# A change to a kernel

A Trainium2 kernel in Tile for eight cores. Each change is traced through the code before it is run; then its result is given, and at the end why.

## The inputs

From the reference program:

~~~python
kernel_name = 'mk_seq_postln_d1_jaxref_r8_e8b795'
~~~

The reference program's inputs, by name, type and shape, before any split over the cores:

~~~text
L0_attn_x: bfloat16 [4, 1024, 128]
L0_attn_Wqa: bfloat16 [128, 64]
L0_attn_Wqb: bfloat16 [64, 128]
L0_attn_Wkva: bfloat16 [128, 32]
L0_attn_Wkvb: bfloat16 [32, 64]
L0_attn_Wout: bfloat16 [128, 128]
L0_attn_bout: bfloat16 [128]
L0_ffn_Wqkv: bfloat16 [6, 128, 3072]
L0_ffn_q_scale: bfloat16 [6, 64]
L0_ffn_k_scale: bfloat16 [6, 64]
L0_ffn_Wo: bfloat16 [6, 1024, 128]
L0_ffn_ln_g: bfloat16 [6, 128]
L0_ffn_ln_b: bfloat16 [6, 128]
L0_ffn_W1: bfloat16 [6, 128, 682]
L0_ffn_b1: bfloat16 [6, 682]
L0_ffn_W2: bfloat16 [6, 341, 128]
L0_ffn_b2: bfloat16 [6, 128]
~~~

## The kernel

This version passes the check below.

~~~python
import numpy as np
import ml_dtypes
import concourse.bass as bass
from concourse import mybir
bf = mybir.dt.bfloat16
f32 = mybir.dt.float32
AF = mybir.ActivationFunctionType
ALU = mybir.AluOpType
AX = mybir.AxisListType
PSUM = bass.MemoryType.PSUM
NEG = -30000.0
DEPTH = 6
def input_shard_spec():
    return {
        "L0_attn_Wqb": (None, "hbm"),
        "L0_attn_Wkvb": (None, "hbm"),
        "L0_attn_Wout": ("hbm", None),
    }
def _bf(a):
    return np.ascontiguousarray(np.asarray(a, np.float32).astype(ml_dtypes.bfloat16))
def _tables():
    t = {}
    t["ident"] = _bf(np.eye(128))
    t["identf"] = np.eye(128).astype(np.float32)
    cen = np.eye(128) - 1.0 / 128
    t["cen"] = _bf(cen)
    t["cenf"] = cen.astype(np.float32)
    t["mean"] = _bf(np.full((128, 128), 1.0 / 128))
    j = np.arange(32)
    inv = 1.0 / 10000.0 ** (2 * j / 64.0)
    base = (2 * j + 0.4 * 64) / (1.4 * 64)
    def rot(theta, sc=1.0):
        m = np.zeros((128, 128))
        for hp in range(2):
            a = 64 * hp + j
            b = a + 32
            m[a, a] = np.cos(theta) * sc
            m[b, a] = -np.sin(theta) * sc
            m[b, b] = np.cos(theta) * sc
            m[a, b] = np.sin(theta) * sc
        return m
    R = np.zeros((128, 32, 128))
    for p in range(32):
        R[:, p, :] = rot(inv * p)
    t["R"] = _bf(R)
    t["M"] = _bf(rot(-32.0 * inv, base**2))
    p = np.arange(32)
    b4 = np.tile(base, 4)[:, None]
    t["sqk"] = np.stack([b4 ** (p / 16.0), b4 ** (-p / 16.0)], 1).astype(np.float32)
    jj, ii = np.meshgrid(np.arange(32), np.arange(32), indexing="ij")
    own = np.where(jj <= ii, 0.0, NEG)
    prv = np.where(jj >= ii, 0.0, NEG)
    col = np.concatenate([prv, own, prv, own], 0)
    m = np.concatenate([col, col], 1)
    m0 = m.copy()
    m0[0:32, 0:32] = NEG
    t["mask2"] = _bf(np.stack([m0, m]))
    kk, qq = np.meshgrid(np.arange(128), np.arange(128), indexing="ij")
    t["causal"] = _bf(np.where(kk <= qq, 0.0, NEG))
    hs = np.zeros((128, 2))
    hs[:64, 0] = 1
    hs[64:, 1] = 1
    t["hsel"] = hs.astype(np.float32)
    oh = np.zeros((6, 6, 256))
    for i in range(6):
        oh[i, i] = 1
    t["onehot"] = _bf(oh.reshape(6, 1536))
    invf = 1.0 / 10000.0 ** (np.arange(0, 8, 2) / 8.0)
    fr = np.outer(np.arange(1024), invf)
    c = np.zeros((80, 1024))
    s = np.zeros((80, 1024))
    for r in range(80):
        c[r] = np.cos(fr[:, (r % 8) // 2])
        s[r] = np.sin(fr[:, (r % 8) // 2])
    t["ropec"] = _bf(c)
    t["ropes"] = _bf(s)
    fl = np.zeros((4, 128, 2), np.float32)
    fl[1:, :, 0] = 1.0
    fl[0, :, 1] = NEG
    o = {"flag": fl, "R": t["R"], "onehot": t["onehot"]}
    o["rope"] = _bf(np.concatenate([c, s], 1))
    o["tb"] = np.ascontiguousarray(np.concatenate([t["ident"], t["causal"], t["cen"], t["M"], t["mask2"][1], t["mean"][:, :1], _bf(hs)], 1))
    o["tf"] = np.ascontiguousarray(
        np.concatenate([t["identf"], t["cenf"], t["sqk"].reshape(128, 64), t["hsel"]], 1).astype(np.float32)
    )
    return o
def kernel(tc, ins, outs):
    nc = tc.nc
    T = {k: nc.inline_tensor(v, name="tab_" + k) for k, v in _tables().items()}
    pid = nc.partition_id()
    seg = pid % 4
    quad = (pid // 4) * 2
    prev = (pid + 7) % 8
    X = ins["L0_attn_x"]
    out = outs[0]
    from contextlib import ExitStack
    with ExitStack() as st:
        cp = st.enter_context(tc.tile_pool(name="const", bufs=1))
        wp = st.enter_context(tc.tile_pool(name="work", bufs=2))
        sp = st.enter_context(tc.tile_pool(name="state", bufs=1))
        lp_ = st.enter_context(tc.tile_pool(name="layer", bufs=2))
        stage1 = ExitStack()
        pbig = stage1.enter_context(tc.tile_pool(name="pbig", bufs=3, space=PSUM))
        psml = stage1.enter_context(tc.tile_pool(name="psml", bufs=2, space=PSUM))
        pstr = []
        def bank(u, shape, dt=f32):
            if not pstr:
                return small(shape, dt)
            return pstr[u].tile(list(shape), dt, tag=f"ps{u}", name=f"ps{u}")
        def big(shape=(128, 1024), dt=f32):
            return pbig.tile(list(shape), dt, tag="big", name="big")
        def small(shape, dt=f32):
            return psml.tile(list(shape), dt, tag="small", name="small")
        def ctile(name, shape, dt=bf, src=None, eng=None):
            t = cp.tile(list(shape), dt, name=name)
            if src is not None:
                (eng or nc.sync).dma_start(out=t[:], in_=src)
            return t
        xB = wp.tile([128, 8, 128], bf, tag="VY", name="xB")
        nc.sync.dma_start(out=xB[:], in_=X[bass.ds(pid // 2, 1)].rearrange("o (c p) d -> p (o c) d", p=128))
        xg = wp.tile([128, 4, 128], bf, tag="PT2", name="xg", bufs=3)
        for j in range(2):
            nc.scalar.dma_start(
                out=xg[:, 2 * j : 2 * j + 2, :],
                in_=X.rearrange("b (g i p) d -> (b g) p i d", i=2, p=128)[bass.ds(pid + 8 * j, 1)].rearrange("o p i d -> p (o i) d"),
            )
        TBW = 128 * 4 + 64 + 1 + 2
        tb = ctile("tb", (128, TBW), src=T["tb"][:, :], eng=nc.scalar)
        ident, causal, cen, M = (tb[:, 128 * i : 128 * i + 128] for i in range(4))
        mask, meanc, hselb = tb[:, 512:576], tb[:, 576:577], tb[:, 577:579]
        WA = cp.tile([128, 96], bf, name="WA")
        nc.sync.dma_start(out=WA[:, 0:64], in_=ins["L0_attn_Wqa"][:, :])
        nc.scalar.dma_start(out=WA[:, 64:96], in_=ins["L0_attn_Wkva"][:, :])
        WB = cp.tile([96, 64], bf, name="WB")
        nc.sync.dma_start(out=WB[0:64, :], in_=ins["L0_attn_Wqb"][:, :])
        nc.scalar.dma_start(out=WB[64:96, 0:32], in_=ins["L0_attn_Wkvb"][:, :])
        rope = wp.tile([80, 2, 1024], bf, tag="aT", name="rope")
        nc.sync.dma_start(out=rope[:], in_=T["rope"].rearrange("p (a b) -> p a b", a=2))
        ropec, ropes = rope[:, 0, :], rope[:, 1, :]
        Wout = ctile("Wout", (64, 128), src=ins["L0_attn_Wout"][:, :], eng=nc.scalar)
        flag = cp.tile([128, 2], f32, name="flag")
        nc.sync.dma_start(out=flag[:], in_=T["flag"][bass.ds(seg, 1)].rearrange("o p f -> (o p) f"))
        prow = cp.tile([31, 128], bf, name="prow")
        nc.gpsimd.dma_start(out=prow[0:6, :], in_=ins["L0_ffn_ln_g"][:, :])
        nc.gpsimd.dma_start(out=prow[6:12, :], in_=ins["L0_ffn_ln_b"][:, :])
        nc.gpsimd.dma_start(out=prow[12:18, :], in_=ins["L0_ffn_b2"][:, :])
        for i, nm in ((18, "L0_ffn_q_scale"), (24, "L0_ffn_k_scale")):
            nc.gpsimd.dma_start(out=prow[i : i + 6, 0:64], in_=ins[nm][:, :])
            nc.gpsimd.dma_start(out=prow[i : i + 6, 64:128], in_=ins[nm][:, :])
        nc.gpsimd.dma_start(out=prow[30:31, :], in_=ins["L0_attn_bout"][:].unsqueeze(0))
        qsb = cp.tile([128, 12, 64], bf, name="qsb")
        nc.gpsimd.dma_start(out=qsb[:, 0:6, :], in_=ins["L0_ffn_q_scale"][:, :].unsqueeze(0).to_broadcast([128, 6, 64]))
        nc.gpsimd.dma_start(out=qsb[:, 6:12, :], in_=ins["L0_ffn_k_scale"][:, :].unsqueeze(0).to_broadcast([128, 6, 64]))
        tf = cp.tile([128, 322], f32, name="tf")
        identf, cenf, hsel = tf[:, 0:128], tf[:, 128:256], tf[:, 320:322]
        sqk = tf[:, 256:320].rearrange("p (a i) -> p a i", a=2)
        onehot = cp.tile([6, 1536], bf, name="onehot")
        mask0 = cp.tile([128, 64], bf, name="mask0")
        nc.vector.tensor_copy(mask0[:], mask)
        nc.vector.tensor_scalar(mask0[0:32, 0:32], mask[0:32, 0:32], flag[0:32, 1:2], None, ALU.add)
        Wl, Wol, W1l, W1g, W2l = {}, {}, {}, {}, {}
        b1r = cp.tile([6, DEPTH, 128], bf, name="b1r")
        nc.gpsimd.memset(b1r[:], 0.0)
        R = ctile("R", (128, 32, 128))
        def load_layer(l):
            w = lp_.tile([128, 3072], bf, tag="Wqkv", name="Wqkv")
            wo = lp_.tile([128, 8, 128], bf, tag="Wo", name="Wo")
            w1 = lp_.tile([128, 6, 128], bf, tag="W1", name="W1")
            w2 = lp_.tile([128, 3, 128], bf, tag="W2", name="W2")
            Wl[l], Wol[l], W1l[l], W2l[l] = w, wo, w1, w2
            W1g[l] = lp_.tile([128, 6, 128], bf, tag="W1g", name="W1g")
            wv = w1[:].rearrange("p (h i) c -> p h (i c)", h=2)
            nc.gpsimd.memset(wv[:, :, 341:384], 0.0)
            nc.gpsimd.memset(w2[64:128, 2, :], 0.0)
            nc.sync.dma_start(out=w[:], in_=ins["L0_ffn_Wqkv"][l])
            nc.sync.dma_start(out=wv[:, :, 0:341], in_=ins["L0_ffn_W1"][l].rearrange("p (h c) -> p h c", h=2))
            nc.sync.dma_start(out=wo[:], in_=ins["L0_ffn_Wo"][l].rearrange("(t p) d -> p t d", p=128))
            W2 = ins["L0_ffn_W2"][l]
            nc.sync.dma_start(out=w2[:, 0:2, :], in_=W2[0:256].rearrange("(i p) d -> p i d", p=128))
            nc.sync.dma_start(out=w2[0:85, 2, :], in_=W2[256:341])
        def late_loads():
            nc.gpsimd.dma_start(out=tf[:], in_=T["tf"][:, :])
            b1 = ins["L0_ffn_b1"]
            for hf in range(2):
                o = 341 * hf
                nc.gpsimd.dma_start(out=b1r[3 * hf : 3 * hf + 2, :, :], in_=b1[:, o : o + 256].rearrange("l (i c) -> i l c", i=2))
                nc.gpsimd.dma_start(out=b1r[3 * hf + 2 : 3 * hf + 3, :, 0:85], in_=b1[:, o + 256 : o + 341].unsqueeze(0))
            nc.gpsimd.dma_start(out=onehot[:], in_=T["onehot"][:, :])
            load_layer(0)
            nc.sync.dma_start(out=R[:], in_=T["R"][:, :, :])
            load_layer(1)
        recy = [sp.tile([128, 8, 4, 128], bf, name=f"recy{i}") for i in range(2)]
        rech = [[sp.tile([128, 8, 48], bf, name=f"rech{j}_{k}") for k in range(2)] for j in range(2)]
        reck = [[sp.tile([128, 8, 256], bf, name=f"reck{j}_{k}") for k in range(2)] for j in range(2)]
        recp = [[sp.tile([128, 8, 16], bf, name=f"recp{j}_{k}") for k in range(2)] for j in range(2)]
        recf = [sp.tile([128, 8, 128], bf, name=f"recf{k}") for k in range(4)]
        allrec = recy + recf + [r for g in (rech, reck, recp) for h in g for r in h]
        cc = st.enter_context(
            tc.collective(replica_groups=[list(range(8))], shared_outs=[r[:] for r in allrec], sems=42)
        )
        free_sems = list(cc.sems)
        def bcast(rec, src):
            sem = free_sems.pop()
            pat = "R p a f -> S p R a f" if len(rec.shape) == 4 else "R p f -> S p R f"
            cc.remote_dma_broadcast_einops(rec[:], src, remote_sem=sem, repeat=pat)
            cc.wait_inc(sem, 16, acquire=[rec[:]])
        WQ = cp.tile([96, 80], bf, name="WQ")
        WR = cp.tile([96, 80], bf, name="WR")
        nc.vector.memset(WQ[:], 0.0)
        nc.vector.memset(WR[:], 0.0)
        nc.vector.tensor_copy(WQ[0:64, 0:64], WB[0:64, :])
        wk = WB[64:96, 0:32].rearrange("p (g d v) -> p g d v", g=2, v=2)
        nc.vector.tensor_copy(WQ[64:96, 64:80].rearrange("p (g d) -> p g d", g=2), wk[:, :, :, 0])
        WV = cp.tile([96, 16], bf, name="WV")
        nc.vector.tensor_copy(WV[64:96, :].rearrange("p (g d) -> p g d", g=2), wk[:, :, :, 1])
        wq2 = WQ[:].rearrange("p (i two) -> p i two", two=2)
        wr2 = WR[:].rearrange("p (i two) -> p i two", two=2)
        nc.vector.tensor_scalar(wr2[:, :, 0], wq2[:, :, 1], -1.0, None, ALU.mult)
        nc.vector.tensor_copy(wr2[:, :, 1], wq2[:, :, 0])
        xT = cp.tile([128, 8, 128], bf, name="xT")
        xp = big((128, 8, 128), bf)
        for c in range(8):
            nc.tensor.transpose(xp[:, c, :], xB[:, c, :], ident)
        nc.vector.tensor_copy(xT[:], xp[:])
        xsegT = cp.tile([128, 4, 128], bf, name="xsegT")
        xgp = small((128, 4, 128), bf)
        for c in range(4):
            nc.tensor.transpose(xgp[:, c, :], xg[:, c, :], ident)
        nc.vector.tensor_copy(xsegT[:], xgp[:])
        xTf = xT[:].rearrange("p a b -> p (a b)")
        ap_ = big((96, 1024))
        for i in range(2):
            nc.tensor.matmul(ap_[:, 512 * i : 512 * i + 512], WA[:], xTf[:, 512 * i : 512 * i + 512], start=True, stop=True)
        AT = wp.tile([96, 1024], bf, tag="VY", name="AT")
        nc.scalar.activation(AT[:], ap_[:], AF.Copy)
        qkp = big((80, 1024))
        qkr = big((80, 1024))
        for i in range(2):
            nc.tensor.matmul(qkp[:, 512 * i : 512 * i + 512], WQ[:], AT[:, 512 * i : 512 * i + 512], start=True, stop=True)
            nc.tensor.matmul(qkr[:, 512 * i : 512 * i + 512], WR[:], AT[:, 512 * i : 512 * i + 512], start=True, stop=True)
        t1 = wp.tile([80, 1024], bf, tag="V", name="t1")
        t2 = wp.tile([80, 1024], bf, tag="VY", name="t2")
        qk = wp.tile([80, 1024], bf, tag="aT", name="qk")
        nc.vector.tensor_tensor(t1[:], qkp[:], ropec, ALU.mult)
        nc.vector.tensor_tensor(t2[:], qkr[:], ropes, ALU.mult)
        nc.vector.tensor_tensor(qk[:], t1[:], t2[:], ALU.add)
        KZ = wp.tile([64, 4, 1024], bf, tag="QK1", name="KZ")
        nc.gpsimd.memset(KZ[:], 0.0)
        for g in range(2):
            for a in range(4):
                r = 32 * g + 8 * a
                (nc.sync if a % 2 else nc.scalar).dma_start(out=KZ[r : r + 8, a, :], in_=qk[64 + 8 * g : 72 + 8 * g, :])
        Vx = cp.tile([128, 8, 2, 9], bf, name="Vx")
        nc.vector.memset(Vx[:], 1.0)
        vps = small((128, 8, 16))
        for c in range(8):
            nc.tensor.matmul(vps[:, c, :], AT[64:96, 128 * c : 128 * c + 128], WV[64:96, :], start=True, stop=True)
        nc.vector.tensor_copy(Vx[:, :, :, 0:8], vps[:].rearrange("p c (g d) -> p c g d", g=2))
        late_loads()
        ppsum = small((128, 31), bf)
        nc.tensor.transpose(ppsum[:], prow[:], ident[0:31, 0:31])
        pc = cp.tile([128, 31], f32, name="pc")
        nc.vector.tensor_copy(pc[:], ppsum[:])
        pcb = cp.tile([128, 31], bf, name="pcb")
        nc.vector.tensor_copy(pcb[:], ppsum[:])
        def clampsmall(t, n):
            m = wp.tile([128, 768], f32, tag="sq", name="clm", bufs=1)
            nc.vector.tensor_tensor(m[:, :n], t, t, ALU.mult)
            nc.vector.tensor_scalar(m[:, :n], m[:, :n], 1e-30, 1e-15, ALU.is_lt, ALU.mult)
            nc.vector.tensor_tensor(t, t, m[:, :n], ALU.add)
        clampsmall(pc[:, 18:30], 12)
        clampsmall(qsb[:].rearrange("p a b -> p (a b)"), 768)
        nw = cp.tile([128, 12], f32, name="nw")
        nc.vector.tensor_tensor(nw[:], pc[:, 18:30], pc[:, 18:30], ALU.mult)
        nc.vector.reciprocal(nw[:], nw[:])
        nsel = cp.tile([128, 12, 2], bf, name="nsel")
        for hp in range(2):
            nc.vector.tensor_scalar(nsel[:, :, hp], nw[:], hsel[:, hp : hp + 1], None, ALU.mult)
        mhalf = cp.tile([128, 128], f32, name="mhalf")
        nc.gpsimd.memset(mhalf[:], -0.5)
        ones = cp.tile([128, 64], bf, name="ones")
        nc.gpsimd.memset(ones[:], 1.0)
        biasT = cp.tile([6, DEPTH, 128], bf, name="biasT")
        def prep_layer(l):
            W = Wl[l]
            for i, o in ((l, 0), (6 + l, 1024)):
                v = W[:, o : o + 1024].rearrange("p (h d) -> p h d", d=64)
                nc.gpsimd.tensor_tensor(v, v, qsb[:, i, :].unsqueeze(1).to_broadcast([128, 16, 64]), ALU.mult)
            bp = bank(0, (128, 6))
            for i in range(6):
                nc.tensor.matmul(bp[:, i : i + 1], W1l[l][:, i, :], pcb[:, 6 + l : 7 + l], start=True, stop=True)
            bs = wp.tile([128, 6], bf, tag="bs", name="bs")
            nc.vector.tensor_copy(bs[:], bp[:])
            bt = bank(0, (6, 128), bf)
            nc.tensor.transpose(bt[:], bs[:], ident)
            nc.vector.tensor_tensor(biasT[:, l, :], bt[:], b1r[:, l, :], ALU.add)
            nc.gpsimd.tensor_scalar(
                W1g[l][:].rearrange("p a b -> p (a b)"), W1l[l][:].rearrange("p a b -> p (a b)"), pc[:, l : l + 1], None, ALU.mult
            )
        linv1 = sp.tile([128, 8, 8], f32, name="linv1")
        ymsg = [sp.tile([128, 4, 128], bf, name=f"ymsg{i}") for i in range(2)]
        for s in (1, 0):
            for hf in range(4):
                c = 2 * hf + s
                O = small((128, 8, 9))
                for kc in range(c + 1):
                    S = big((128, 2, 4, 128))
                    diag = kc == c
                    if diag:
                        for g in range(2):
                            nc.tensor.matmul(
                                S[:, g], ident, causal.unsqueeze(1).to_broadcast([128, 4, 128]),
                                start=True, stop=False, skip_group_check=True,
                            )
                    for a in range(4):
                        for g in range(2):
                            nc.tensor.matmul(
                                S[:, g, a, :], KZ[32 * g : 32 * g + 32, a, 128 * kc : 128 * kc + 128],
                                qk[32 * g : 32 * g + 32, 128 * c : 128 * c + 128],
                                start=not diag, stop=True, skip_group_check=True,
                            )
                    PT = wp.tile([128, 8, 128], bf, tag="PT2", name="PT1", bufs=3)
                    nc.scalar.activation(
                        PT[:].rearrange("p a b -> p (a b)"), S[:].rearrange("p g a b -> p (g a b)"), AF.Exp, scale=8.0**-0.5
                    )
                    for h in range(8):
                        nc.tensor.matmul(
                            O[:, h, :], PT[:, h, :], Vx[:, kc, h // 4, :],
                            start=(kc == 0 and h == 0), stop=(kc == c), skip_group_check=True,
                        )
                nc.vector.reciprocal(linv1[:, c, :], O[:, :, 8])
                at = wp.tile([128, 64], bf, tag="at1", name="at1")
                nc.vector.tensor_tensor(
                    at[:].rearrange("p (h d) -> p h d", d=8), O[:, :, 0:8],
                    linv1[:, c, :].unsqueeze(2).to_broadcast([128, 8, 8]), ALU.mult,
                )
                atp = small((64, 128), bf)
                nc.tensor.transpose(atp[:], at[:], ident)
                ats = wp.tile([64, 128], bf, tag="ats1", name="ats1")
                nc.vector.tensor_copy(ats[:], atp[:])
                yp = small((128, 128))
                nc.tensor.matmul(yp[:], Wout[:], ats[:], start=True, stop=True)
                nc.vector.tensor_copy(ymsg[s][:, hf, :], yp[:])
            bcast(recy[s], ymsg[s][:])
            if s == 1:
                prep_layer(0)
        stage1.close()
        for u in range(2):
            pstr.append(st.enter_context(tc.tile_pool(name=f"pstr{u}", bufs=4, space=PSUM)))
        def layernorm(u, out_ap, xc, m):
            n = 128 * m
            sq = wp.tile([128, 256], bf, tag="fsq", name="fsq")
            nc.scalar.activation(sq[:, :n], xc[:], AF.Square)
            xcs = wp.tile([128, 256], f32, tag="xcs", name="xcs")
            nc.scalar.activation(xcs[:, :n], xc[:], AF.Copy)
            yield 0.5
            vp = bank(u, (128, m))
            for i in range(m):
                nc.tensor.matmul(vp[:, i : i + 1], sq[:, 128 * i : 128 * i + 128], meanc, start=True, stop=True)
            yield 0.25
            v = wp.tile([128, 2], f32, tag="rv", name="rv")
            nc.vector.tensor_scalar(v[:, :m], vp[:], 1e-5, None, ALU.add)
            yield 0.25
            r = wp.tile([128, 2], f32, tag="rr", name="rr")
            nc.gpsimd.tensor_tensor(r[:, :m], v[:, :m], mhalf[:, 0:m], ALU.pow)
            yield 0.9
            rB = bank(u, (128, n))
            for i in range(m):
                nc.tensor.transpose(rB[:, 128 * i : 128 * i + 128], r[:, i : i + 1].to_broadcast([128, 128]), identf)
            yield 0.45
            nc.vector.tensor_tensor(out_ap, xcs[:, :n], rB[:], ALU.mult)
            yield 0.5
        x1 = [sp.tile([128, 256], f32, name=f"x1_{u}") for u in range(2)]
        def first_ln(j, i):
            y = wp.tile([128, 128], f32, tag="y1", name="y1")
            a, b = (
                recy[i][:, bass.ds(quad + 4 * j + k, 1), bass.ds(seg, 1), :].rearrange("p a b f -> p (a b f)") for k in range(2)
            )
            nc.vector.tensor_tensor(y[:], a, b, ALU.add)
            z = wp.tile([128, 128], f32, tag="z1", name="z1")
            nc.vector.scalar_tensor_tensor(z[:], y[:], pc[:, 30:31], xsegT[:, 2 * j + i, :], ALU.add, ALU.add)
            yield 0.6
            zc = bank(j, (128, 128))
            nc.tensor.matmul(zc[:], cenf, z[:], start=True, stop=True)
            yield 0.6
            yield from layernorm(j, x1[j][:, 128 * i : 128 * i + 128], zc, 1)
        def make_xs(xs, f):
            f(xs[64:128, 1:257], slice(64, 128))
            f(xs[0:64, 0:256], slice(0, 64))
        xs_cur = {}
        xs2 = {}
        xcur = list(x1)
        xms = {}
        I32 = mybir.dt.int32
        def nosync(ins, prev):
            tc.add_manual_dep(
                ins.ins, prev.ins.name,
                mybir.DependencyInfo(mybir.DependencyClass.NoSync, mybir.DependencyReason.DATA), reason="table order",
            )
        def layer_input(l, u, f):
            xs = wp.tile([128, 257], bf, tag=f"xsa{u}", name=f"xsa{u}", bufs=2)
            make_xs(xs, f)
            xs_cur[u] = xs
            nc.gpsimd.memset(xs[0:64, 256:257], 0.0)
            bcast(rech[u][l % 2], xs[:, 209:257])
        linv2 = sp.tile([128, DEPTH * 4, 16], bf, name="linv2")
        def rsqrt_norm(n2, n, w, rb):
            def tl(nm, dt):
                return wp.tile([n, w], dt, tag=nm, name=nm)
            x = tl("nv", f32)[:]
            nc.vector.tensor_scalar(x, n2, 1e-24, None, ALU.max)
            yield 0.28
            it = tl("it", I32)[:]
            nc.vector.tensor_scalar(it, x.bitcast(I32), 1, -1, ALU.logical_shift_right, ALU.bitwise_xor)
            yield 0.24
            iy = tl("iy", I32)[:]
            nc.vector.tensor_scalar(iy, it, 1.0, float(0x5F3759E0), ALU.mult, ALU.add)
            y = iy.bitcast(f32)
            hh, tt = tl("nh", f32)[:], tl("nt", f32)[:]
            yield 0.24
            nc.vector.tensor_tensor(hh, y, y, ALU.mult)
            yield 0.28
            nc.vector.tensor_tensor(hh, hh, x, ALU.mult)
            yield 0.28
            nc.vector.tensor_scalar(tt, hh, 0.375, -1.25, ALU.mult, ALU.add)
            yield 0.24
            nc.vector.tensor_tensor(tt, tt, hh, ALU.mult)
            yield 0.28
            nc.vector.scalar_tensor_tensor(rb[:], tt, 1.875, y, ALU.add, ALU.mult)
            yield 0.3
        def bcast_norm(u, rb, i0, n):
            rp = bank(u, (128, 8, n), bf)
            for t in range(8):
                for hp in range(2):
                    i1 = i0 + 2 * t + hp
                    nc.tensor.transpose(
                        rp[64 * hp : 64 * hp + 64, t, :], rb[:, i1 : i1 + 1].to_broadcast([n, 64]), ident[0:n, 0:n],
                        tile_position=(0, 64 * hp),
                    )
            return rp
        P = {}
        def proj(l, u):
            W, xs = Wl[l], xs_cur[u]
            qk1 = wp.tile([128, 2, 8, 256], bf, tag="QK1", name="QK1")
            sq = wp.tile([128, 2, 8, 256], bf, tag="sq", name="sq", bufs=1)
            V = wp.tile([128, 2, 1024], bf, tag="V", name="V")
            VY = wp.tile([128, 2, 1024], bf, tag="VY", name="VY")
            P["V", u], P["VY", u] = V, VY
            rbs = {}
            def qk_mm(c, k):
                ps = bank(u, (128, 4, 128))
                for t in range(4):
                    o = 1024 * (1 - k // 2) + 128 * (4 * (k % 2) + t)
                    nc.tensor.matmul(ps[:, t, :], W[:, o : o + 128], xs[:, 128 * c : 128 * c + 128], start=True, stop=True)
                return ps
            def qk_evac(c, k, ps):
                v = (slice(None), 1 - k // 2, slice(4 * (k % 2), 4 * (k % 2) + 4), slice(128 * c, 128 * c + 128))
                nc.scalar.activation(qk1[v], ps[:], AF.Copy)
                (nc.vector if k % 2 else nc.gpsimd).tensor_tensor(sq[v], qk1[v], qk1[v], ALU.mult)
            def v_mm(c, i):
                vp = bank(u, (128, 512))
                nc.tensor.matmul(
                    vp[:], xs[:, 128 * c : 128 * c + 128], W[:, 2048 + 512 * i : 2560 + 512 * i], start=True, stop=True
                )
                return vp
            def v_evac(c, i, vp):
                nc.scalar.activation(V[:, c, 512 * i : 512 * i + 512], vp[:], AF.Copy)
            def norms(c):
                n2 = bank(u, (128, 2, 16))
                for a in (1, 0):
                    for t in range(8):
                        nc.tensor.matmul(
                            n2[:, a, 2 * t : 2 * t + 2], sq[:, a, t, 128 * c : 128 * c + 128], nsel[:, 6 * a + l, :],
                            start=True, stop=True,
                        )
                return n2
            def scale(c, a):
                rp = bcast_norm(u, rbs[c], 16 * a, 128)
                yield 0.9
                v = qk1[:, a, :, 128 * c : 128 * c + 128]
                nc.vector.tensor_tensor(v, v, rp[:], ALU.mult)
            jobs = [(qk_mm, qk_evac, 1, k) for k in range(4)] + [(v_mm, v_evac, 1, k) for k in range(2)]
            jobs += [(qk_mm, qk_evac, 0, k) for k in range(4)] + [(v_mm, v_evac, 0, k) for k in range(2)]
            newton = {}
            def step(c):
                if c in newton:
                    return next(newton[c], None)
            last = None
            hx = wp.tile([128, 48], bf, tag="hx", name="hx")
            for n, (mm, ev, c, k) in enumerate(jobs):
                if n == 5:
                    nc.gpsimd.tensor_copy(hx[:], rech[u][l % 2][:, bass.ds(prev, 1), :].rearrange("p a f -> p (a f)"))
                    nc.gpsimd.tensor_scalar(xs[64:128, 0:1], hx[64:128, 47:48], flag[64:128, 0:1], None, ALU.mult)
                ps = mm(c, k)
                if n == 7:
                    n2 = norms(1)
                    rbs[1] = wp.tile([128, 32], bf, tag="rb", name="rb")
                    newton[1] = rsqrt_norm(n2[:].rearrange("p a h -> p (a h)"), 128, 32, rbs[1])
                yield 0.25
                if n >= 8:
                    step(1)
                if last:
                    last[0](*last[1:])
                yield 0.25
                if n >= 8:
                    step(1)
                last = (ev, c, k, ps)
            last[0](*last[1:])
            nc.sync.dma_start(out=VY[32:128, :, :], in_=V[0:96, :, :])
            nc.sync.dma_start(out=VY[0:32, 1, :], in_=V[96:128, 0, :])
            for d in newton[1]:
                yield d
            n2 = norms(0)
            yield 0.5
            rbs[0] = wp.tile([128, 32], bf, tag="rb", name="rb")
            newton[0] = rsqrt_norm(n2[:].rearrange("p a h -> p (a h)"), 128, 32, rbs[0])
            for a in (1, 0):
                for d in scale(1, a):
                    step(0)
                    yield 0.3
                    step(0)
                    yield 0.3
                    step(0)
                    yield 0.3
            for d in newton[0]:
                yield d
            for a in (1, 0):
                yield from scale(0, a)
            for i in range(2):
                vh = bank(u, (32, 512))
                nc.tensor.matmul(vh[:], hx[:, 15:47], W[:, 2048 + 512 * i : 2560 + 512 * i], start=True, stop=True)
                yield 0.35
                nc.scalar.activation(VY[0:32, 0, 512 * i : 512 * i + 512], vh[:], AF.Copy)
            KK = wp.tile([128, 64, 64], bf, tag="KK", name="KK")
            P["KK", u] = KK
            Q = wp.tile([128, 64, 32], bf, tag="Q", name="Q")
            P["Q", u] = Q
            src = qk1[:].rearrange("p a t (b i) -> p (a t b) i", i=32)
            KB = KK[:].rearrange("p (t b) i -> p t b i", b=8)
            kx = wp.tile([128, 8, 32], bf, tag="kx", name="kx")
            def rot_mm(g):
                ps = bank(u, (128, 4, 128))
                for i in range(4):
                    nc.tensor.matmul(ps[:, i, :], R[:, 4 * g + i, :], src[:, :, 4 * g + i], start=True, stop=True, skip_group_check=True)
                return ps
            def rot_evac(g, ps, a):
                dst = KK[:, :, 32 + 4 * g : 36 + 4 * g] if a else Q[:, :, 4 * g : 4 * g + 4]
                nc.vector.tensor_tensor(
                    dst, ps[:, :, 64 * a : 64 * a + 64].rearrange("p i m -> p m i"),
                    sqk[:, a, 4 * g : 4 * g + 4].unsqueeze(1).to_broadcast([128, 64, 4]), ALU.mult,
                )
            def m_mm(g):
                ps = bank(u, (128, 8, 8, 8))
                nc.tensor.matmul(
                    ps[:].rearrange("p t b i -> p (t b) i"), M, KK[:, :, 32 + 8 * g : 40 + 8 * g], start=True, stop=True
                )
                return ps
            def m_evac(g, ps):
                nc.scalar.activation(KB[:, :, 1:8, 8 * g : 8 * g + 8], ps[:, :, 0:7, :], AF.Copy)
                nc.scalar.activation(kx[:, :, 8 * g : 8 * g + 8], ps[:, :, 7, :], AF.Copy)
            pss = {0: rot_mm(0)}
            mps = {}
            for g in range(8):
                yield 0.3
                rot_evac(g, pss[g], 1)
                if g + 1 < 8:
                    pss[g + 1] = rot_mm(g + 1)
                if g % 2 == 0 and g:
                    mps[g // 2 - 1] = m_mm(g // 2 - 1)
                yield 0.35
                rot_evac(g, pss[g], 0)
                if g % 2 == 0 and g:
                    m_evac(g // 2 - 1, mps[g // 2 - 1])
            mps[3] = m_mm(3)
            yield 0.4
            m_evac(3, mps[3])
            bcast(reck[u][l % 2], kx[:].rearrange("p t i -> p (t i)"))
        def attn(l, u):
            x = xcur[u]
            Q, KK = P["Q", u], P["KK", u]
            aT = wp.tile([128, 8, 256], bf, tag="aT", name="aT")
            xs = wp.tile([128, 257], bf, tag=f"xsf{u}", name=f"xsf{u}", bufs=2)
            xm = wp.tile([128, 256], f32, tag=f"xm{u}", name="xm")
            xs2[u], xms[u] = xs, xm
            nc.gpsimd.memset(xs[0:64, 256:257], 0.0)
            for c in (1, 0):
                if c == 0:
                    nc.vector.tensor_copy(
                        KK[:].rearrange("p (t b) i -> p t b i", b=8)[:, :, 0, 0:32],
                        reck[u][l % 2][:, bass.ds(prev, 1), :].rearrange("p a (t i) -> p (a t) i", i=32),
                    )
                    yield 0.3
                mk = mask if c else mask0[:]
                PT = wp.tile([128, 2, 8, 2, 32], bf, tag="PT2", name="PT2", bufs=3)
                def s_mm(hp):
                    S = bank(u, (128, 8, 2, 32))
                    nc.tensor.matmul(
                        S[:].rearrange("p t r i -> p t (r i)"), ident, mk.unsqueeze(1).to_broadcast([128, 8, 64]),
                        start=True, stop=False, skip_group_check=True,
                    )
                    pr = slice(64 * hp, 64 * hp + 64)
                    for t in range(8):
                        for b in range(4):
                            rt, r = b // 2, b % 2
                            m = 8 * t + 4 * c + b
                            nc.tensor.matmul(
                                S[64 * rt : 64 * rt + 64, t, r, :], KK[pr, m, :], Q[pr, m, :],
                                start=False, stop=True, skip_group_check=True, tile_position=(64 * hp, 64 * rt),
                            )
                        if t % 4 == 3:
                            yield 0.5
                    nc.scalar.activation(
                        PT[:, hp].rearrange("p b c d -> p (b c d)"), S[:].rearrange("p b c d -> p (b c d)"), AF.Exp, scale=8.0
                    )
                yield from s_mm(0)
                yield from s_mm(1)
                yield 0.7
                V, VY = P["V", u][:, c, :], P["VY", u][:, c, :]
                lp = bank(u, (128, 16))
                for hp in range(2):
                    for tq in range(4):
                        nc.tensor.matmul(
                            lp[:, 8 * hp + 2 * tq : 8 * hp + 2 * tq + 2], PT[:, hp, 2 * tq : 2 * tq + 2].rearrange("p t r i -> p (t r i)"),
                            hselb, start=True, stop=True, skip_group_check=True,
                        )
                yield 0.25
                li = linv2[:, 4 * l + 2 * u + c, :]
                with nc.allow_low_precision(reason="softmax denominators feed a bf16 product"):
                    nc.vector.reciprocal(li, lp[:])
                osb = wp.tile([128, 2, 512], bf, tag="osb", name="osb")
                for rt in range(2):
                    O = bank(u, (128, 8, 2, 32))
                    rows = slice(64 * rt, 64 * rt + 64)
                    for t in range(8):
                        for r in range(2):
                            for hp in range(2):
                                vt = V if r else VY
                                h = 2 * t + hp
                                nc.tensor.matmul(
                                    O[64 * hp : 64 * hp + 64, t, r, :], vt[rows, 64 * h : 64 * h + 64], PT[rows, hp, t, r, :],
                                    start=True, stop=True, skip_group_check=True, tile_position=(64 * rt, 64 * hp),
                                )
                        if t % 4 == 3:
                            yield 0.5
                    nc.scalar.activation(osb[:, rt, :], O[:].rearrange("p b c d -> p (b c d)"), AF.Copy)
                lb = bank(u, (128, 2, 4, 128), bf)
                for rt in range(2):
                    for tq in range(4):
                        for hp in range(2):
                            i1 = 8 * hp + 2 * tq + rt
                            nc.tensor.transpose(
                                lb[64 * hp : 64 * hp + 64, rt, tq, :], li[:, i1 : i1 + 1].to_broadcast([128, 64]), ident,
                                tile_position=(0, 64 * hp),
                            )
                yield 0.6
                dst = aT[:, :, 128 * c : 128 * c + 128].rearrange("p t (rt f) -> p rt t f", rt=2)
                nc.vector.tensor_tensor(
                    dst, osb[:].rearrange("p rt (t f) -> p rt t f", t=8),
                    lb[:].rearrange("p rt q (t f) -> p rt (q t) f", f=64), ALU.mult,
                )
                yield 0.7
                cs = slice(128 * c, 128 * c + 128)
                yp = bank(u, (128, 128))
                for t in range(8):
                    nc.tensor.matmul(yp[:], Wol[l][:, t, :], aT[:, t, cs], start=(t == 0), stop=(t == 7))
                yield 0.7
                nc.vector.tensor_tensor(xs[64:128, 128 * c + 1 : 128 * c + 129], yp[64:128], x[64:128, cs], ALU.add)
                nc.vector.tensor_tensor(xs[0:64, cs], yp[0:64], x[0:64, cs], ALU.add)
                if c:
                    bcast(recp[u][l % 2], xs[:, 241:257])
                nc.vector.tensor_tensor(xm[:, cs], yp[:], x[:, cs], ALU.add)
        def ffn(l, u):
            xm, xs = xms[u], xs2[u]
            hsrc = recp[u][l % 2][64:128, bass.ds(prev, 1), 15:16].rearrange("p a f -> p (a f)")
            nc.gpsimd.tensor_scalar(xs[64:128, 0:1], hsrc, flag[64:128, 0:1], None, ALU.mult)
            yield 0.5
            xc = bank(u, (128, 256))
            nc.tensor.matmul(xc[:], cen, xs[:, 0:256], start=True, stop=True)
            yield 0.4
            xn = wp.tile([128, 256], bf, tag="xn", name="xn")
            yield from layernorm(u, xn[:], xc, 2)
            gl = wp.tile([128, 3, 256], bf, tag="gl", name="gl")
            hT = wp.tile([128, 3, 256], bf, tag="hT", name="hT")
            def hg_mm(g, w, ts):
                hg = bank(u, (128, 2, 256))
                o = 768 * g + 256 * ts.start
                nc.tensor.matmul(hg[:, 0:w, :], biasT[:, l, :], onehot[:, o : o + 256 * w], start=True, stop=False, skip_group_check=True)
                for i in range(w):
                    nc.tensor.matmul(hg[:, i, :], W1g[l][:, 3 * g + ts.start + i, :], xn[:], start=False, stop=True, skip_group_check=True)
                return hg
            for w, ts in ((2, slice(0, 2)), (1, slice(2, 3))):
                hg = hg_mm(1, w, ts)
                yield 0.3 + 0.2 * w
                ha = hg_mm(0, w, ts)
                nc.scalar.activation(gl[:, ts, :], hg[:, 0:w, :], AF.Gelu)
                yield 0.3 + 0.25 * w
                nc.vector.tensor_tensor(hT[:, ts, :], ha[:, 0:w, :], gl[:, ts, :], ALU.mult)
            yield 0.5
            fp = bank(u, (128, 256))
            for i in range(3):
                nc.tensor.matmul(fp[:], W2l[l][:, i, :], hT[:, i, :], start=(i == 0), stop=(i == 2))
            yield 0.6
            b2 = pc[:, 12 + l : 13 + l]
            if l + 1 < DEPTH:
                layer_input(
                    l + 1, u, lambda o, p: nc.vector.scalar_tensor_tensor(o, fp[p], b2[p], xm[p], ALU.add, ALU.add)
                )
            xo = wp.tile([128, 256], f32, tag=f"xo{u}", name="xo")
            nc.vector.scalar_tensor_tensor(xo[:], fp[:], b2, xm[:], ALU.add, ALU.add)
            xcur[u] = xo
            yield 0.8
            if l + 1 == DEPTH:
                for c in range(2):
                    final(u, 2 * u + c, xo[:, 128 * c : 128 * c + 128], x1[u][:, 128 * c : 128 * c + 128])
        def final(u, s, x, x0):
            z = wp.tile([128, 128], f32, tag="z1", name="z1")
            nc.vector.tensor_tensor(z[:], x, x0, ALU.add)
            zc = bank(u, (128, 128))
            nc.tensor.matmul(zc[:], z[:], cenf, start=True, stop=True)
            v = wp.tile([128, 1], f32, tag="fv", name="fv")
            sq = wp.tile([128, 256], bf, tag="fsq", name="fsq")
            nc.scalar.activation(sq[:, 0:128], zc[:], AF.Square, accum_out=v[:])
            v2 = wp.tile([128, 1], f32, tag="fv2", name="fv2")
            nc.vector.tensor_scalar(v2[:], v[:], 1.0 / 128, 1e-5, ALU.mult, ALU.add)
            r = wp.tile([128, 1], f32, tag="fr", name="fr")
            nc.gpsimd.tensor_tensor(r[:], v2[:], mhalf[:, 0:1], ALU.pow)
            ob = wp.tile([128, 128], bf, tag="ob", name="ob")
            nc.vector.tensor_scalar(ob[:], zc[:], r[:, 0:1], None, ALU.mult)
            bcast(recf[s], ob[:])
            o4 = out.rearrange("(s q) (g i p) d -> s i p (q g) d", s=2, i=2, p=128)
            nc.sync.dma_start(out=o4[s // 2, s % 2], in_=recf[s][:])
        def stream(u):
            yield OFFSET * u
            for i in (1, 0):
                yield from first_ln(u, i)
            layer_input(0, u, lambda o, p: nc.gpsimd.tensor_copy(o, x1[u][p]))
            yield 0.8
            for l in range(DEPTH):
                if u and 0 < l < DEPTH - 1:
                    load_layer(l + 1)
                yield from proj(l, u)
                yield from attn(l, u)
                if u == 0 and l + 1 < DEPTH:
                    prep_layer(l + 1)
                yield from ffn(l, u)
        OFFSET = 10.0
        ET = mybir.EngineType
        with tc.manual_schedule(engines={ET.PE, ET.Pool}):
            streams = [stream(0), stream(1)]
            now = [0.0, 0.0]
            live = [0, 1]
            while live:
                u = min(live, key=lambda k: (now[k], k))
                d = next(streams[u], None)
                if d is None:
                    live.remove(u)
                else:
                    now[u] += d
        for u in range(2):
            print("stream", u, now[u])
~~~

## The check

Each version is built for the chip and then run in the instruction-level simulator with its race detector on. The run must end, and the outputs must be finite and agree with the reference within bounds. A version can fail by a data race, a semaphore race, a deadlock, NaN or inf, wrong values, a read of memory that it has not written, or a refusal by the build. The simulator fills memory that was never written with NaN and refuses most reads of bytes that still belong to an earlier tile. Tile gives a tile its slot at its first write; tiles of one tag take their slots in the order in which the code first writes them, while other ready work may be reordered; a deadlock over slots is found when the kernel is built.

## Change 1, to the kernel above

~~~diff
--- before.py
+++ after.py
@@ -743,7 +743,7 @@
                 if u == 0 and l + 1 < DEPTH:
                     prep_layer(l + 1)
                 yield from ffn(l, u)
-        OFFSET = 10.0
+        OFFSET = 1.5
         ET = mybir.EngineType
         with tc.manual_schedule(engines={ET.PE, ET.Pool}):
             streams = [stream(0), stream(1)]
~~~

### Trace

1. The diff has one hunk. `OFFSET = 10.0` becomes `OFFSET = 1.5`. It is read in `yield OFFSET * u`, so only the virtual start of stream 1 moves. No shape, bank count, semaphore or index changes. What moves is the order in which the two generators emit code, and with it the order of first writes to shared tags (`sq`, `QK1`, `V`, `VY`, `KK`, `PT2`, `ps0`/`ps1`) and the order on PE and Pool, which `tc.manual_schedule(engines={ET.PE, ET.Pool})` takes as written.

2. The lag. The loop picks `min(live, key=lambda k: (now[k], k))` and adds the yielded value. Both streams yield the same sequence apart from the first value: 0 for stream 0, 1.5 for stream 1. Stream 1 therefore emits each point 1.5 units after stream 0, where formerly it was 10.

3. Do the layer weights stay ordered? `load_layer(l + 1)` is emitted by stream 1 at its start of layer l, 1.5 after stream 0 started that layer. Stream 0 has by then finished layer l-1, whose slot is reused. `prep_layer(l + 1)` comes in stream 0 after `attn(l)`. The job loop of `proj` alone takes 12 × 0.5 = 6.0, so for l = 1 the load of layer 2 (at 1.5) precedes its prep. The same holds for the last load, at l = 4. `Wl[l + 1]` exists when read.

4. PSUM tags: `bank(u, ...)` uses `pstr[u]`, with separate tags `ps0` and `ps1` of 4 slots each. The streams share no slot there.

5. Tags with two slots: `QK1`, `V`, `VY`, `Q`, `KK`, `aT` are each taken once per stream per layer. Two slots hold one tile from each stream, so two concurrent streams fit in principle.

6. The tag with one slot: `sq = wp.tile([128, 2, 8, 256], bf, tag="sq", name="sq", bufs=1)`. Each stream takes it in every `proj`. Call stream 0's tile A and stream 1's tile B, layer 0, with time measured from stream 0's entry into `proj(0, 0)`.

7. Writes of A. `qk_evac` runs one job late, through `last`, after the first `yield 0.25` of the next job. Job n is thus evacuated at 0.5(n+1) + 0.25. The writer is `(nc.vector if k % 2 else nc.gpsimd).tensor_tensor(sq[v], ...)`, so Pool writes k = 0 and 2.
   - Job 0 (c=1, k=0): 0.75, Pool.
   - Job 2 (c=1, k=2): 1.75, Pool.
   - Job 6 (c=0, k=0): 3.75, Pool.
   - Job 8 (c=0, k=2): 4.75, Pool.

8. Reads of A. `norms(1)` is emitted at n == 7, time 3.5. `norms(0)` follows the job loop and the rest of `newton[1]`. The Newton generator has 8 yields, and the steps at n = 8 to 11, two per job, consume all 8, so `norms(0)` is emitted at 6.0.

9. First write of B. Stream 1's job 0 is evacuated at 1.5 + 0.75 = 2.25, on Pool since k = 0. With the old lag this was 10.75, after A's last reader at 6.0. Now it falls between A's Pool writes at 1.75 and 3.75.

10. Can B's write proceed? B needs the only slot of `sq`, still held by A. A's release depends on all its accessors, including the Pool writes of jobs 6 and 8 and the PE reads in `norms(0)`. On Pool those writes stand behind B's write at 2.25. The cycle is: B's Pool write waits for A's release; A's release needs A's Pool write of job 6; that write waits behind B's write.

11. Could the order be loosened? Pool is named in `manual_schedule`, so code order is kept. Moving only the DVE or ScalarE work does not free A, because two of A's remaining writers are Pool instructions. PE adds a second edge: `norms(0)` of stream 0 at 6.0 follows `norms(1)` of stream 1 at 5.0, which reads B.

12. Correctness of data elsewhere: the broadcasts keep one semaphore each through `free_sems.pop()`, 2 + 36 + 4 = 42, matching `sems=42`. The new emission order only permutes which number each gets.

13. Weighing. The slot cycle on `sq` in layer 0 is certain under any timing and is met while the build schedules, before any value or race can be checked. The forecast is a deadlock over the one `sq` slot, reported at build.

Verdict before the run: it deadlocks (chance of passing: 3 in 100).

### Result

The version deadlocked.

~~~text
concourse.bass_interp.DeadlockException: Deadlock detected!
Tile Wqkv_2681 (needed by I-2688, InstDMACopy from kernel.py::175) is waiting for a slot of tag 'Wqkv' (without tag= or offset=, a tile's tag is its name) of pool 'layer' (bufs=2); all of that tag's slots are held by Wqkv_252, Wqkv_265.
Tile Wo_2682 (needed by I-2690, InstDMACopy from kernel.py::177) is waiting for a slot of tag 'Wo' (without tag= or offset=, a tile's tag is its name) of pool 'layer' (bufs=2); all of that tag's slots are held by Wo_253, Wo_266.
Tile W2_2684 (needed by I-2691, InstDMACopy from kernel.py::179) is waiting for a slot of tag 'W2' (without tag= or offset=, a tile's tag is its name) of pool 'layer' (bufs=2); all of that tag's slots are held by W2_255, W2_268.
Tile sq_1238 (needed by I-1275, InstTensorTensor from kernel.py::459) is waiting for a slot of tag 'sq' (without tag= or offset=, a tile's tag is its name) of pool 'work' (bufs=1); all of that tag's slots are held by sq_1207.
If the tiles on a line above must be live at the same time, raise bufs= for their tag or give some of them another tag.
Core 0, ins I-1270, InstTensorCopy from kernel.py::492 deadlocked waiting for instruction I-1262, InstTensorTensor from kernel.py::459 to start in instruction I-1270
Core 0, ins I-1271, InstTensorScalarPtr from kernel.py::493 deadlocked waiting for instruction I-1270, InstTensorCopy from kernel.py::492 to complete in instruction I-1271
Core 0, ins I-1283, InstMatmult from kernel.py::454 deadlocked waiting for instruction I-1271, InstTensorScalarPtr from kernel.py::493 to complete in instruction I-1283
Core 0, ins I-1284, InstMatmult from kernel.py::454 deadlocked waiting for instruction I-1271, InstTensorScalarPtr from kernel.py::493 to complete in instruction I-1284
Core 0, ins I-1284, InstMatmult from kernel.py::454 deadlocked waiting for instruction I-1283, InstMatmult from kernel.py::454 to start in instruction I-1284
[cut]
~~~

## Trying a fix

Steps 9 and 10 found this. `sq_1207` is stream 0's tile and `sq_1238` stream 1's; Pool's I-1270, the `hx` copy, waits behind line 459's I-1262, likely stream 1's first square. One `sq` tile per half `c`, in two half-sized slots, supplies the overlap without more SBUF.

~~~diff
--- before.py
+++ after.py
@@ -265,5 +265,5 @@
         nc.vector.tensor_copy(pcb[:], ppsum[:])
         def clampsmall(t, n):
-            m = wp.tile([128, 768], f32, tag="sq", name="clm", bufs=1)
+            m = wp.tile([128, 768], f32, tag="sq", name="clm", bufs=2)
             nc.vector.tensor_tensor(m[:, :n], t, t, ALU.mult)
             nc.vector.tensor_scalar(m[:, :n], m[:, :n], 1e-30, 1e-15, ALU.is_lt, ALU.mult)
@@ -443,5 +443,5 @@
             W, xs = Wl[l], xs_cur[u]
             qk1 = wp.tile([128, 2, 8, 256], bf, tag="QK1", name="QK1")
-            sq = wp.tile([128, 2, 8, 256], bf, tag="sq", name="sq", bufs=1)
+            sq = {c: wp.tile([128, 2, 8, 128], bf, tag="sq", name="sq", bufs=2) for c in (1, 0)}
             V = wp.tile([128, 2, 1024], bf, tag="V", name="V")
             VY = wp.tile([128, 2, 1024], bf, tag="VY", name="VY")
@@ -457,5 +457,5 @@
                 v = (slice(None), 1 - k // 2, slice(4 * (k % 2), 4 * (k % 2) + 4), slice(128 * c, 128 * c + 128))
                 nc.scalar.activation(qk1[v], ps[:], AF.Copy)
-                (nc.vector if k % 2 else nc.gpsimd).tensor_tensor(sq[v], qk1[v], qk1[v], ALU.mult)
+                (nc.vector if k % 2 else nc.gpsimd).tensor_tensor(sq[c][v[:3] + (slice(None),)], qk1[v], qk1[v], ALU.mult)
             def v_mm(c, i):
                 vp = bank(u, (128, 512))
@@ -471,5 +471,5 @@
                     for t in range(8):
                         nc.tensor.matmul(
-                            n2[:, a, 2 * t : 2 * t + 2], sq[:, a, t, 128 * c : 128 * c + 128], nsel[:, 6 * a + l, :],
+                            n2[:, a, 2 * t : 2 * t + 2], sq[c][:, a, t, :], nsel[:, 6 * a + l, :],
                             start=True, stop=True,
                         )
~~~

Each stream reads its `c=1` squares in `norms(1)` before job 6 first writes the `c=0` tile, so each holds at most one slot of two. Two slots of 4096 bytes equal the old 8192, whereas doubling the full tile would pass the roughly 208 KiB usable by this count. The other two-slot tags also hold one tile per stream. The remaining risk is a second fault that the deadlock hid, such as a tag miscounted under the closer interleaving. Chance of passing: 86 in 100.

The patched version passed the check.

The run confirms that two half-sized `sq` slots serve both streams at `OFFSET = 1.5`; it was in the simulator only, not on a chip. The patch cures the fault and keeps the lag. It gives up some freedom: `c=0` squares may wait for `norms(1)`. The full-size doubling was not run. "The other two-slot tags also hold one tile per stream" is false: `Wqkv` holds one tile per layer, and `xsa0` serves one stream.

## Why change 1 failed

The rule, from the code and the message, is that a tile must not be first written on an engine of fixed order ahead of work there that its slot's holder still needs before release. The old lag protected the single `sq` slot by letting stream 0 emit its last read in `norms(0)` before stream 1's first square. The waits for `Wqkv`, `Wo` and `W2` are likely consequences.

On a chip. The build stops while the instructions are being ordered, so no program exists and nothing reaches a chip.

The trace in hindsight. Two steps slip in details that decide nothing. Step 1 lists `ps0`/`ps1` among the shared tags, but each belongs to one stream, as step 4 says. Step 7's formula fails for job 11, which has no next job and is evacuated after the loop at 6.0. Steps 9 and 10 hold and decided the case.

Step 10 followed the cycle through job 6's write at 3.75. The printed chain shows an earlier victim on Pool, the `hx` copy at 2.5; both stand behind the same write. Step 11's second edge, on PE, recounts correctly but is not in the printed part of the message. In the patched version stream 1's `norms(1)` still comes at 5.0 and stream 0's `norms(0)` at 6.0. That order is harmless there, because stream 1's `c=1` tile no longer needs stream 0's `c=0` tile to be released.

To carry over. When a change shifts the lag between two interleaved streams, place each first write that finds all slots of its tag held against the remaining accesses of the tile whose slot it takes. On an engine whose order is fixed by hand, neither that write nor work that waits for it may come before work there that the slot's release still needs.
